# A change to a kernel

A Trainium2 kernel in raw Bass. Each change is traced through the code before it is run; then its result is given, and at the end why.

## The inputs

From the reference program:

~~~python
kernel_name = 'mk_perceiver_d1_seqx_r8_818b73'
~~~

The reference program's inputs, by name, type and shape:

~~~text
x: float32 [4, 128, 128]
ctx_1024: float32 [4, 2048, 128]
mask_BxS2_bk0: bool [4, 2048]
L0_xattn_ln_x_g: float32 [128]
L0_xattn_ln_x_b: float32 [128]
L0_xattn_ln_l_g: float32 [128]
L0_xattn_ln_l_b: float32 [128]
L0_xattn_q_gamma: float32 [64]
L0_xattn_k_gamma: float32 [64]
L0_xattn_W_q: float32 [128, 128]
L0_xattn_W_kv: float32 [128, 256]
L0_xattn_W_out: float32 [128, 128]
L0_xattn_b_out: float32 [128]
L0_attn_Wk: float32 [128, 128]
L0_attn_bk: float32 [128]
L0_attn_Wv: float32 [128, 128]
L0_attn_bv: float32 [128]
L0_attn_Wq: float32 [128, 128]
L0_attn_bq: float32 [128]
L0_attn_Wo: float32 [128, 128]
L0_attn_bo: float32 [128]
L0_ffn_gate_w: float32 [8, 128]
L0_ffn_weight: float32 [8, 128, 128]
~~~

## The kernel

This version passes the check below. Parts that the changes do not touch are left out, as marked.

~~~python
from contextlib import ExitStack
import concourse.bass as bass
import numpy as np
from concourse import mybir
ALU = mybir.AluOpType
ACT = mybir.ActivationFunctionType
F32 = mybir.dt.float32
U8 = mybir.dt.uint8
U32 = mybir.dt.uint32
AX = mybir.AxisListType
P = 128
B = 4
S2 = 2048
H = 2
DH = P // H
E = 8
TG = 4
TPB = S2 // P
GPB = TPB // TG
NG = B * GPB
LN_EPS = 1e-5
SSQ_MIN = DH * 1e-16
DECAY, LR = 0.99, 0.01
FIRST = dict(g_l=(0, 1), b_l=(1, 2), g_x=(2, 3), b_x=(3, 4), ident=(4, 132), cent=(132, 260), wq=(260, 388),
             wk=(388, 516), wv=(516, 644), wout=(644, 772))
LATER = dict(decay=(0, 128), wkT=(128, 256), wvT=(256, 384), wqT=(384, 512), woT=(512, 640), gate=(640, 648))
ROWS = dict(bk=(0, 128), bv=(128, 256), bq=(256, 384), e_last=(384, 512))
BCAST = dict(b_out=(0, 128), b_o=(128, 256), q_gamma=(256, 320), k_gamma=(320, 384), iota=(384, 392))
def build(nc, x, ctx_x, mask, first, later, rows, bcast, experts, out):
    ctx = ExitStack()
    with ctx:
        def sb(name, shape, dt=F32):
            return ctx.enter_context(nc.sbuf_tensor(name, shape, dt))
# ... lines 34 to 40 left out
        w2_ = {k: w2[:, a:z] for k, (a, z) in LATER.items()}
# ... lines 42 to 44 left out
        bc_ = {k: bc[:, a:z] for k, (a, z) in BCAST.items()}
        ident = w1_["ident"]
        wexp = sb("wexp", [P, E, P])
# ... lines 48 to 50 left out
        xres = sb("xres", [P, B, P])
        xmid = sb("xmid", [P, B, P])
        xctx = sb("xctx", [P, GPB, TG, P])
        zt = sb("zt", [P, GPB, TG, P])
        zT = sb("zT", [P, 2, TG, P])
        ksq = sb("ksq", [P, TG * P])
        sims = sb("sims", [P, 2, TG * H, P])
        prob = sb("prob", [P, GPB, TG, H * P])
# ... lines 59 to 61 left out
        vo = sb("vo", [P, 2, H, P + 1])
        gam = sb("gam", [P, H, DH])
        zl = sb("zl", [P, B, P])
        zlT = sb("zlT", [P, B, P])
        qksq = sb("qksq", [P, 2, B * P])
        qn = sb("qn", [P, B * H, DH])
        qg = sb("qg", [P, B, P])
        qT = sb("qT", [P, B, P])
        qw = sb("qw", [P, 2, B, H, P])
        siml = sb("siml", [P, B * H, P])
        probl = sb("probl", [P, B, H * P])
        y = sb("y", [P, 2, B, H, P])
        bst = sb("bst", [P, TG, 6])
        stt = sb("stt", [P, 6, TG])
        nb = sb("nb", [P, 12])
        nl = sb("nl", [P, 12])
        ny = sb("ny", [P, 12])
        nt = sb("nt", [P, 2, 12])
        nr = sb("nr", [P, 2, 12])
        rs = sb("rs", [P, 2, TG])
        nm = sb("nm", [P, 2, TG])
        mk = sb("mk", [P, 2, TG])
        qnb = sb("qnb", [P, 16])
        qnl = sb("qnl", [P, 16])
        qny = sb("qny", [P, 16])
        qnt = sb("qnt", [P, 2, 16])
        qnr = sb("qnr", [P, 16])
        w2t = sb("w2t", [P, 3, P])
        g2 = sb("g2", [P, 2, P])
        zT2 = sb("zT2", [P, B, P])
        uT = sb("uT", [P, B, P])
        att = sb("att", [P, B, P])
        v2 = sb("v2", [P, B, P])
# ... lines 95 to 101 stand in the diff
        dif = sb("dif", [P, B])
# ... lines 103 to 110 stand in the diff
        pS = [ps(f"pS{i}", [P, TG * H, P]) for i in range(2)]
        pY = ps("pY", [P, 512])
        SA, SB_ = pS[0][:, 0:4, :], pS[0][:, 4:8, :]
        SC, SD = pS[1][:, 0:4, :], pS[1][:, 4:8, :]
        s_x = sem("s_x_loaded")
        s_w1 = sem("s_first_weights_loaded")
        s_bc = sem("s_vectors_loaded")
        s_w2 = sem("s_later_weights_loaded")
        s_mask = sem("s_mask_loaded")
        s_exp_w = sem("s_expert_weights_loaded")
        s_ctx = [sem(f"s_context_loaded{i}") for i in range(GPB)]
        s_out = sem("s_out_stored")
        dv = sem("s_vector_step")
        s_maskf = sem("s_mask_float")
        s_amat = sem("s_a_ready")
        s_lnin = sem("s_latent_variance")
        s_lnout = sem("s_latent_rsqrt")
        s_zl = sem("s_latents_normalised")
        s_pe0 = sem("s_weight_products")
        s_wcopy = sem("s_weight_products_copied")
        s_lT = sem("s_latents_transposed")
        s_lTc = sem("s_latents_transposed_copied")
        s_qk = sem("s_q_and_k_of_latents")
        s_qksq = sem("s_q_and_k_squared")
        s_qnb = sem("s_q_and_k_sums")
        s_qny = sem("s_q_and_k_rsqrt")
        s_qg = sem("s_q_scaled")
        s_qT = sem("s_q_transposed")
        s_qTc = sem("s_q_transposed_copied")
        s_qw = sem("s_qw_product")
        s_qwc = sem("s_qw_copied")
        s_siml = sem("s_latent_scores")
        s_simlc = sem("s_latent_scores_scaled")
        s_probl = sem("s_latent_probs")
        s_yl = sem("s_latent_sums")
        s_ylc = sem("s_latent_sums_copied")
        s_lns = sem("s_group_scale_ready")
        s_z = sem("s_group_normalised")
        s_slot = sem("s_slot_free_for_pool")
        s_T = sem("s_group_transposed")
        s_Tc = sem("s_group_transposed_copied")
        s_K = sem("s_group_keys")
        s_Ksq = sem("s_group_keys_squared")
        s_nb = sem("s_group_sums_ready")
        s_ny = sem("s_group_rsqrt")
        s_S = sem("s_group_scores")
        s_Sc = sem("s_group_scores_scaled")
        s_P = sem("s_group_probs")
# ... lines 159 to 166 stand in the diff
        def run_steps(eng, step):
            for i in range(GPB):
                step(-1, i)
            with eng.Fori(0, B - 1) as b:
                for i in range(GPB):
                    step(b, i)
            for i in range(GPB):
                step(B - 1, i)
        @block.sync
        def _(sp):
            sp.dma_start(xin[:], x.rearrange("b s d -> s b d")).then_inc(s_x, 16)
            sp.dma_start(w1[:], first).then_inc(s_w1, 16)
            src = ctx_x.rearrange("b (p j t) d -> j p b (t d)", p=P, j=GPB)
            def load(b, i):
                if isinstance(b, int) and b < 0:
                    pass
                else:
                    sp.wait_ge(s_z, (TG + 1) * (GPB * b + i + 1))
                sp.dma_start(xctx[:, i, :, :].rearrange("p t d -> p (t d)"),
                             src[i, :, bass.ds(b + 1, 1), :].rearrange("p b n -> p (b n)")).then_inc(s_ctx[i], 16)
            for i in range(GPB):
                load(-1, i)
            sp.dma_start(w2[:], later).then_inc(s_w2, 16)
            with sp.Fori(0, B - 1) as b:
# ... lines 191 to 199 stand in the diff
            def step(b, i):
                if has(b, i, 4):
                    g4 = GPB * b + i + 4
                    pool.wait_ge(s_mask, 16)
                    pool.wait_ge(s_lns, g4 + 1)
                    if not (isinstance(b, int) and b < 0):
                        pool.wait_ge(s_PV, g4 + 1)
                    pool.sem_inc(s_slot, 1)
                    for t in range(TG):
                        nc.gpsimd.tensor_scalar(zt[:, i, t, 0:P - 1], xctx[:, i, t, 0:P - 1], rs[:, i % 2, t:t + 1],
# ... lines 210 to 215 stand in the diff
            act.dma_start(bc[:], bcast.partition_broadcast(P)).then_inc(s_bc, 16)
            act.dma_start(row[:], rows).then_inc(s_bc, 16)
            def rsqrt_guess(src, mid, dst, ready, done, n):
                act.wait_ge(ready, n)
                nc.scalar.activation(mid, src, ACT.Ln).then_inc(done, 1)
                act.wait_ge(done, 2 * n - 1)
                nc.scalar.activation(dst, mid, ACT.Exp, scale=-0.5).then_inc(done, 1)
            def copy(dst, src, ready, n, done):
                act.wait_ge(ready, n)
                nc.scalar.copy(dst, src).then_inc(done, 1)
            rsqrt_guess(qnb[:, 0:B], qnl[:, 0:B], qny[:, 0:B], s_lnin, s_lnout, 1)
            rsqrt_guess(qnb[:, 4:4 + B], qnl[:, 4:4 + B], qny[:, 4:4 + B], s_lnin, s_lnout, 2)
            copy(wproj[:], SA[:, 0:3, :], s_pe0, 1, s_wcopy)
            copy(wT[:].rearrange("p a b d -> p (a b) d"), SB_, s_pe0, 2, s_wcopy)
            copy(zlT[:], pT[:], s_lT, 1, s_lTc)
            for n in range(2):
                act.wait_ge(s_qk, n + 1)
                nc.scalar.activation(qksq[:, n, :], pK[n][:], ACT.Square).then_inc(s_qksq, 1)
            for h in range(H):
                copy(vo[:, :, h, 0:P], [SC, SD][h][:, 0:2, :], s_pe0, 3, s_wcopy)
            rsqrt_guess(qnb[:], qnl[:], qny[:], s_qnb, s_qny, 1)
            copy(qT[:], pT[:], s_qT, 1, s_qTc)
            for n in range(2 * H):
                copy(qw[:, n // H, :, n % H, :], [SA, SB_, SC, SD][n], s_qw, n + 1, s_qwc)
            copy(w2t[:], pK[0][:, 0:3 * P].rearrange("p (a d) -> p a d", a=3), s_pe0, 4, s_wcopy)
            copy(g2[:], pK[1][:, 0:2 * P].rearrange("p (a d) -> p a d", a=2), s_pe0, 5, s_wcopy)
            act.wait_ge(s_simlc, 1)
            nc.scalar.activation(probl[:].rearrange("p b n -> p (b n)"), siml[:].rearrange("p a n -> p (a n)"),
                                 ACT.Exp).then_inc(s_probl, 1)
            copy(y[:, 0].rearrange("p b h n -> p (b h) n"), pS[1][:], s_yl, 1, s_ylc)
            def step(b, i):
                g = GPB * b + i
                if has(b, i, 2):
                    act.wait_ge(s_K, g + 3)
                    if not (isinstance(b, int) and g + 2 < 1):
                        act.wait_ge(s_nb, g + 4)
                    nc.scalar.activation(ksq[:], pK[i % 2][:], ACT.Square).then_inc(s_Ksq, 1)
                if has(b, i, 1):
                    k = (i + 1) % GPB
                    act.wait_ge(s_Sc, g + 2)
                    act.wait_ge(s_PV, g + 2)
                    nc.scalar.activation(prob[:, k].rearrange("p t n -> p (t n)"),
                                         sims[:, k % 2].rearrange("p a n -> p (a n)"), ACT.Exp).then_inc(s_P, 1)
                if has(b, i, 2) or has(b, i, 4):
                    lo, hi = (0 if has(b, i, 2) else 8), (12 if has(b, i, 4) else 8)
                    n = g + 5
                    act.wait_ge(s_nb, n)
                    nc.scalar.activation(nl[:, lo:hi], nb[:, lo:hi], ACT.Ln).then_inc(s_ny, 1)
                    act.wait_ge(s_ny, 2 * n - 1)
                    nc.scalar.activation(ny[:, lo:hi], nl[:, lo:hi], ACT.Exp, scale=-0.5).then_inc(s_ny, 1)
                if has(b, i, 0) and i == GPB - 1:
                    act.wait_ge(s_PV, GPB + g + 1)
                    nc.scalar.copy(y[:, 1].rearrange("p b h n -> p b (h n)")[:, bass.ds(b, 1), :]
                                   .rearrange("p o n -> p (o n)"), pY[:, 0:H * P]).then_inc(s_Y, 1)
                if has(b, i, 3):
# ... lines 271 to 284 stand in the diff
            pe.sem_inc(s_PV, GPB)
            pe.sem_inc(s_Y, 1)
            pe.wait_ge(s_amat, 2)
            pe.wait_ge(s_w1, 16)
            mm(SA[:, 0, :], amat[:, 0, :], w1_["wq"])
            mm(SA[:, 1, :], amat[:, 0, :], w1_["wk"])
            mm(SA[:, 2, :], amat[:, 1, :], w1_["wk"]).then_inc(s_pe0, 1)
            am = amat[:].rearrange("p a d -> p (a d)")
            mm(SB_[:, 0:2, :].rearrange("p a d -> p (a d)"), w1_["wk"], am)
            mm(SB_[:, 2:4, :].rearrange("p a d -> p (a d)"), w1_["wv"], am).then_inc(s_pe0, 1)
            pe.wait_ge(s_zl, 2)
            for b in range(B):
                last = nc.tensor.transpose(pT[:, b, :], zl[:, b, :], ident)
            last.then_inc(s_lT, 1)
            pe.wait_ge(s_wcopy, 1)
            pe.wait_ge(s_lTc, 1)
            for n in range(2):
                for b in range(B):
                    last = mm(pK[n][:, b * P:(b + 1) * P], zlT[:, b, :], wproj[:, n, :])
                last.then_inc(s_qk, 1)
            pe.wait_ge(s_wcopy, 2)
            for a in range(2):
                for h in range(H):
                    r = slice(h * DH, (h + 1) * DH)
                    last = mm([SC, SD][h][:, a, :], wT[r, 1, a, :], w1_["wout"][r, :])
            last.then_inc(s_pe0, 1)
            pe.wait_ge(s_qg, 1)
            for b in range(B):
                last = nc.tensor.transpose(pT[:, b, :], qg[:, b, :], ident)
            last.then_inc(s_qT, 1)
            pe.wait_ge(s_qTc, 1)
            pe.wait_ge(s_wcopy, 4)
            for n in range(2 * H):
                a, h = n // H, n % H
                r = slice(h * DH, (h + 1) * DH)
                mm([SA, SB_, SC, SD][n].rearrange("p b d -> p (b d)"), wT[r, 0, a, :],
                   qT[r, :, :].rearrange("p b d -> p (b d)")).then_inc(s_qw, 1)
            pe.wait_ge(s_w2, 16)
            pe.wait_ge(s_bc, 32)
            pe.wait_ge(s_qg, 1)
            pe.wait_ge(s_qksq, 2)
            for n, (w, o) in enumerate((("wkT", "bk"), ("wvT", "bv"), ("wqT", "bq"))):
                mm(pK[0][:, n * P:(n + 1) * P], w2_[w], w1_["cent"], start=True, stop=False)
                last = mm(pK[0][:, n * P:(n + 1) * P], row_[o], row_["e_last"], start=False, stop=True)
            last.then_inc(s_pe0, 1)
            pe.wait_ge(s_wcopy, 5)
            mm(pK[1][:, 0:P], w2t[:, 2, :], w2t[:, 0, :])
            mm(pK[1][:, P:2 * P], w2t[:, 1, :], w2_["woT"]).then_inc(s_pe0, 1)
            pe.wait_ge(s_qwc, 4)
            for b in range(B):
                last = mm(pS[0][:, 2 * b:2 * b + 2, :].rearrange("p h n -> p (h n)"), zlT[:, b, :],
                          qw[:, 0, b].rearrange("p h n -> p (h n)"))
            last.then_inc(s_siml, 1)
            pe.wait_ge(s_probl, 1)
            for b in range(B):
                last = mm(pS[1][:, 2 * b:2 * b + 2, :].rearrange("p h n -> p (h n)"), zl[:, b, :], probl[:, b, :])
# ... lines 341 to 348 stand in the diff
                        pe.wait_ge(s_Y, b + 1)
                    for t in range(TG):
                        last = mm(pY[:, 0:H * P], zt[:, i, t, :], prob[:, i, t, :],
                                  start=(i == 0 and t == 0), stop=(i == GPB - 1 and t == TG - 1))
                    last.then_inc(s_PV, 1)
                if has(b, i, 2):
                    k = i % 2
                    pe.wait_ge(s_Tc, g + 3)
                    if not (isinstance(b, int) and g + 2 < 2):
                        pe.wait_ge(s_Ksq, g + 1)
                    for t in range(TG):
                        last = mm(pK[k][:, t * P:(t + 1) * P], zT[:, k, t, :], wproj[:, 2, :])
                    last.then_inc(s_K, 1)
                    if not (isinstance(b, int) and g + 2 < 2):
                        pe.wait_ge(s_Sc, g + 1)
                    q = qw[:, 1].rearrange("p b h n -> p b (h n)")[:, bass.ds(b + (i + 2) // GPB, 1), :]\
                        .rearrange("p o n -> p (o n)")
                    for t in range(TG):
                        last = mm(pS[k][:, 2 * t:2 * t + 2, :].rearrange("p h n -> p (h n)"), zT[:, k, t, :], q)
                    last.then_inc(s_S, 1)
                if has(b, i, 3):
                    pe.wait_ge(s_z, (TG + 1) * (g + 4))
                    if not (isinstance(b, int) and g + 3 < 1):
                        pe.wait_ge(s_Tc, g + 3)
                    for t in range(TG):
# ... lines 374 to 427 stand in the diff
                dve.wait_ge(dv, chain[0])
            def ln_terms(src, tmp, var, ln):
                for t in range(TG):
                    last = v.bn_stats(bst[:, t, :], src[:, t, :])
                ln(last)
                v.tensor_tensor(tmp[:, 0], bst[:, :, 1], bst[:, :, 4], ALU.add)
                ln(v.tensor_tensor(tmp[:, 1], bst[:, :, 1], bst[:, :, 4], ALU.subtract))
                v.scalar_tensor_tensor(tmp[:, 2], bst[:, :, 2], LN_EPS * P, bst[:, :, 5], ALU.add, ALU.add)
                ln(v.scalar_tensor_tensor(tmp[:, 3], tmp[:, 1], 0.25, tmp[:, 1], ALU.mult, ALU.mult))
                return v.scalar_tensor_tensor(var, tmp[:, 2], 1.0 / P, tmp[:, 3], ALU.mult, ALU.add)
            def newton(val, guess, tmp, dst, ln):
                ln(v.tensor_tensor(tmp[:, 0], guess, guess, ALU.mult))
                ln(v.scalar_tensor_tensor(tmp[:, 1], tmp[:, 0], -0.5, val, ALU.mult, ALU.mult))
                return v.scalar_tensor_tensor(dst, tmp[:, 1], 1.5, guess, ALU.add, ALU.mult)
            dve.wait_ge(s_w1, 16)
            for a, n in enumerate("lx"):
                link(v.tensor_scalar(amat[:, a, :], w1_["cent"], w1_["g_" + n], None, ALU.mult))
                v.tensor_copy(amat[:, a, P - 1:P], w1_["b_" + n]).then_inc(s_amat, 1)
                v.tensor_copy(vo[:, a, :, P], ident[:, P - 1:P].to_broadcast([P, H]))
            dve.wait_ge(s_x, 16)
            ln_terms(xin, stt[:, 0:4], qnb[:, 0:B], link).then_inc(s_lnin, 1)
            dve.wait_ge(s_lnin, 1)
            dve.wait_ge(s_lnout, 2)
            link(newton(qnb[:, 0:B], qny[:, 0:B], qnt[:, :, 0:B], qnr[:, 0:B], link))
            link(v.tensor_tensor(stt[:, 4], qnr[:, 0:B], qnr[:, 0:B], ALU.mult))
            v.tensor_scalar(qnb[:, 4:4 + B], stt[:, 4], -LN_EPS, 1.0 + LN_EPS, ALU.mult, ALU.add).then_inc(s_lnin, 1)
            dve.wait_ge(s_lnout, 4)
            dve.wait_ge(s_lnin, 2)
            link(newton(qnb[:, 4:4 + B], qny[:, 4:4 + B], qnt[:, :, 4:4 + B], qnr[:, 4:4 + B], link))
            link(v.tensor_tensor(stt[:, 5], qnr[:, 0:B], qnr[:, 4:4 + B], ALU.mult))
            link(v.scalar_tensor_tensor(stt[:, 4], stt[:, 0], -0.5, stt[:, 5], ALU.mult, ALU.mult))
            def normalise(dst, src, scale, offset, done):
                for b in range(B):
                    last = v.tensor_scalar(dst[:, b, :], src[:, b, :], scale[:, b:b + 1], offset[:, b:b + 1],
                                           ALU.mult, ALU.add)
                last.then_inc(done, 1)
            normalise(zl, xin, stt[:, 5], stt[:, 4], s_zl)
            dve.wait_ge(s_zl, 1)
            v.memset(zl[:, :, P - 1], 1.0).then_inc(s_zl, 1)
            dve.wait_ge(s_bc, 32)
            v.tensor_tensor(xres[:], xin[:], bc_["b_out"].rearrange("p (o d) -> p o d", o=1).to_broadcast([P, B, P]), ALU.add)
            link(v.scalar_tensor_tensor(gam[:], bc_["q_gamma"].rearrange("p (o d) -> p o d", o=1).to_broadcast([P, H, DH]),
                                   float(DH) ** 0.5,
                                   bc_["k_gamma"].rearrange("p (o d) -> p o d", o=1).to_broadcast([P, H, DH]),
                                   ALU.mult, ALU.mult))
# ... lines 473 to 476 left out
            link(v.tensor_reduce(qnb[:], qksq[:].rearrange("p a (n d) -> p (a n) d", d=DH), AX.X, ALU.add))
            v.tensor_scalar(qnb[:], qnb[:], SSQ_MIN, None, ALU.max).then_inc(s_qnb, 1)
            dve.wait_ge(s_qnb, 1)
            dve.wait_ge(s_qny, 2)
            link(newton(qnb[:], qny[:], qnt[:], qnr[:], link))
            link(v.tensor_tensor(qn[:], pK[0][:].rearrange("p (n d) -> p n d", d=DH),
                                 qnr[:, 0:8].rearrange("p (n o) -> p n o", o=1).to_broadcast([P, B * H, DH]), ALU.mult))
            v.tensor_tensor(qg[:], qn[:].rearrange("p (b h) d -> p b (h d)", b=B),
                            gam[:].rearrange("p (o h) d -> p o (h d)", o=1).to_broadcast([P, B, P]), ALU.mult)\
                .then_inc(s_qg, 1)
            dve.wait_ge(s_siml, 1)
            v.tensor_tensor(siml[:], pS[0][:],
                            qnr[:, 8:16].rearrange("p (n o) -> p n o", o=1).to_broadcast([P, B * H, P]), ALU.mult)\
                .then_inc(s_simlc, 1)
            base = chain[0]
            links = [0]
            LINKS = 10
            def step(b, i):
                g = GPB * b + i
                n = [0]
                def ln(ins):
                    n[0] += 1
                    ins.then_inc(dv, 1)
                    dve.wait_ge(dv, base + LINKS * (g + 4) + n[0])
                lns, keys = has(b, i, 4), has(b, i, 2)
                first_step = isinstance(b, int) and g == -4
                if lns:
                    dve.wait_ge(s_ctx[i], 16 * (b + 2))
                    if not first_step:
                        dve.wait_ge(s_ny, 2 * (g + 4))
                    last = ln_terms(xctx[:, i], stt[:, 0:4], nb[:, 8:12], ln)
                    if not keys:
                        last.then_inc(s_nb, 1)
                    else:
                        ln(last)
                if keys:
                    dve.wait_ge(s_Ksq, g + 3)
                    ln(v.tensor_reduce(nb[:, 0:8], ksq[:].rearrange("p (n d) -> p n d", d=DH), AX.X, ALU.add))
                    v.tensor_scalar(nb[:, 0:8], nb[:, 0:8], SSQ_MIN, None, ALU.max).then_inc(s_nb, 1)
                if lns or keys:
                    lo, hi = (0 if keys else 8), (12 if lns else 8)
                    dve.wait_ge(s_ny, 2 * (g + 5))
                    dve.wait_ge(s_nb, g + 5)
                    ln(newton(nb[:, lo:hi], ny[:, lo:hi], nt[:, :, lo:hi], nr[:, i % 2, lo:hi], ln))
                if lns:
                    if not (isinstance(b, int) and g + 4 < 2):
                        dve.wait_ge(s_z, (TG + 1) * (g + 3))
                    mg = maskf[:, bass.ds(b + 1, 1), i * TG:(i + 1) * TG].rearrange("p o t -> p (o t)")
                    v.tensor_copy(mk[:, i % 2, :], mg)
                    ln(v.tensor_tensor(rs[:, i % 2, :], nr[:, i % 2, 8:12], mg, ALU.mult))
                    v.scalar_tensor_tensor(nm[:, i % 2, :], stt[:, 0], -0.5, rs[:, i % 2, :], ALU.mult, ALU.mult)\
                        .then_inc(s_lns, 1)
                if keys:
                    dve.wait_ge(s_S, g + 3)
                    if not (isinstance(b, int) and g + 2 < 2):
                        dve.wait_ge(s_P, g + 1)
                    v.tensor_tensor(sims[:, i % 2], pS[i % 2][:],
                                    nr[:, i % 2, 0:8].rearrange("p (n o) -> p n o", o=1).to_broadcast([P, TG * H, P]),
                                    ALU.mult).then_inc(s_Sc, 1)
                assert n[0] <= LINKS
# ... lines 537 to 596 stand in the diff
    a = {k.replace("L0_", ""): np.ascontiguousarray(v) for k, v in inputs.items()}
    eye = np.eye(P, dtype=np.float32)
    cent = eye.copy()
    cent[P - 1, :] = -1.0
    cent[:, P - 1] = 0.0
    t = np.arange(P)
    lag = t[None, :] - 1 - t[:, None]
    decay = np.where(lag >= 0, LR * DECAY ** np.maximum(lag, 0).astype(np.float64), 0.0).astype(np.float32)
    e_last = eye[P - 1]
    wkv = a["xattn_W_kv"]
    first = np.concatenate([a["xattn_ln_l_g"][:, None], a["xattn_ln_l_b"][:, None], a["xattn_ln_x_g"][:, None],
                            a["xattn_ln_x_b"][:, None], eye, cent, a["xattn_W_q"], wkv, a["xattn_W_out"]], axis=1)
    later = np.concatenate([decay, a["attn_Wk"].T, a["attn_Wv"].T, a["attn_Wq"].T, a["attn_Wo"].T,
                            a["ffn_gate_w"].T], axis=1)
    rows = np.concatenate([a["attn_bk"], a["attn_bv"], a["attn_bq"], e_last])[None]
    bcast = np.concatenate([a["xattn_b_out"], a["attn_bo"], a["xattn_q_gamma"], a["xattn_k_gamma"],
                            np.arange(E, dtype=np.float32)])
    arrays = {"x": a["x"], "ctx": a["ctx_1024"], "mask": a["mask_BxS2_bk0"], "first": first,
              "later": later, "rows": rows, "bcast": bcast, "experts": a["ffn_weight"]}
    arrays = {k: np.ascontiguousarray(v) for k, v in arrays.items()}
    nc = bacc.Bacc("TRN2", target_bir_lowering=False, num_devices=1)
    args = [nc.dram_tensor(k, v.shape, mybir.dt.from_np(v.dtype), kind="ExternalInput").ap() for k, v in arrays.items()]
    out = nc.dram_tensor("out", (B, P, P), F32, kind="ExternalOutput").ap()
    build(nc, *args, out)
    return run(nc, [arrays], core_ids=[0]).results[0]["out"]
~~~

## The check

Each version is built for the chip and then run in the instruction-level simulator with its race detector on. The run must end, and the outputs must be finite and agree with the reference within bounds. A version can fail by a data race, a semaphore race, a deadlock, NaN or inf, wrong values, a read of memory that it has not written, or a refusal by the build. The simulator fills memory that was never written with NaN and refuses most reads of bytes that still belong to an earlier tile.

## Change 1, to the kernel above

~~~diff
--- before.py
+++ after.py
@@ -95,7 +95,7 @@
         den = sb("den", [P, B, H])
         xl3 = sb("xl3", [P, B, P])
         zT3 = sb("zT3", [P, B, P])
-        logit = sb("logit", [P, B, E])
+        mv = sb("mv", [P, B, 2])
         top = sb("top", [P, B, 8])
         topi = sb("topi", [P, B, 8], U32)
         topf = sb("topf", [P, B, 2])
@@ -103,8 +103,10 @@
         ex = sb("ex", [P, B])
         wt2 = sb("wt2", [P, B, 2])
         ex1 = sb("ex1", [P, B])
-        we0 = sb("we0", [P, B, E])
+        hot = sb("hot", [P, B, 2, E])
+        hotw = sb("hotw", [P, B, 2, E])
         we = sb("we", [P, B, E])
+        wex = sb("wex", [P, 2, E, P])
         acc = sb("acc", [P, B, 2, P])
         pT = ps("pT", [P, TG, P])
         pK = [ps(f"pK{i}", [P, TG * P]) for i in range(2)]
@@ -159,8 +161,18 @@
         s_PV = sem("s_group_summed")
         s_Y = sem("s_batch_sums_copied")
         s_t = {n: sem("s_tail_" + n) for n in
-               ("o", "var1", "rsq1", "z2", "T2", "T2c", "u", "uc", "sv", "att", "v2", "y2", "var2", "rsq2",
-                "z3", "T3", "T3c", "logit", "dif", "exp", "e", "acc")}
+               ("o", "res", "bo", "var1", "rsq1", "off1", "z2", "T2", "T2c", "u", "uc", "s", "v", "att", "v2", "y2",
+                "var2", "rsq2", "off2", "z3", "T3", "T3c", "logit", "logc", "dif", "exp", "we", "e", "scaled",
+                "sum", "acc")}
+        PARTS = [(0, B - 1), (B - 1, B)]
+        EXPERT_ORDER = [0, 2, 1, 3]
+        o_banks = [pT[:].rearrange("p t d -> p (t d)"), pK[0][:, :], pK[1][:, :]]
+        def o_at(b, h):
+            if b < B - 1:
+                return o_banks[b][:, h * (P + 1):(h + 1) * (P + 1)]
+            return [SA, SB_][h].rearrange("p a n -> p (a n)")[:, 0:P + 1]
+        e_banks = [[SA, SB_], [SC, SD], [p[:].rearrange("p (e h) -> p e h", h=P) for p in pK],
+                   [pT[:], pY[:].rearrange("p (e h) -> p e h", h=P)]]
         block = ctx.enter_context(nc.Block())
         def has(b, i, k):
             return not isinstance(b, int) or 0 <= GPB * b + i + k < NG
@@ -191,9 +203,11 @@
                 for i in range(GPB):
                     load(b, i)
             sp.dma_start(wexp[:], experts.rearrange("e d h -> d e h")).then_inc(s_exp_w, 16)
-            sp.wait_ge(s_t["acc"], B)
-            sp.dma_start(out.rearrange("b s d -> s b d"), xmid[:]).then_inc(s_out, 16)
-            sp.wait_ge(s_out, 16)
+            for n in range(2):
+                sp.wait_ge(s_t["acc"], 2 * n + 2)
+                sp.dma_start(out[2 * n:2 * n + 2].rearrange("b s d -> s b d"), xmid[:, 2 * n:2 * n + 2, :])\
+                    .then_inc(s_out, 16)
+            sp.wait_ge(s_out, 32)
         @block.gpsimd
         def _(pool):
             pool.dma_start(mask8[:], mask.rearrange("b (p t) -> p b t", p=P)).then_inc(s_mask, 16)
@@ -210,6 +224,12 @@
                                                 nm[:, i % 2, t:t + 1], ALU.mult, ALU.add).then_inc(s_z, 1)
                     nc.gpsimd.tensor_copy(zt[:, i, :, P - 1], mk[:, i % 2, :]).then_inc(s_z, 1)
             run_steps(pool, step)
+            pool.wait_ge(s_bc, 32)
+            for n, (lo, hi) in enumerate(PARTS):
+                pool.wait_ge(s_t["res"], n + 1)
+                nc.gpsimd.tensor_tensor(xmid[:, lo:hi, :], xres[:, lo:hi, :],
+                                        bc_["b_o"].rearrange("p (o d) -> p o d", o=1).to_broadcast([P, hi - lo, P]),
+                                        ALU.add).then_inc(s_t["bo"], 1)
         @block.scalar
         def _(act):
             act.preload_act_table_set("natural_log_exp_and_others")
@@ -271,14 +291,43 @@
                     act.wait_ge(s_T, g + 4)
                     nc.scalar.copy(zT[:, (i + 1) % 2], pT[:]).then_inc(s_Tc, 1)
             run_steps(act, step)
-            rsqrt_guess(qnb[:, 0:B], qnl[:, 0:B], qny[:, 0:B], s_t["var1"], s_t["rsq1"], 1)
-            copy(zT2[:], pT[:], s_t["T2"], 1, s_t["T2c"])
-            copy(uT[:].rearrange("p b s -> p (b s)"), pK[0][:], s_t["u"], 1, s_t["uc"])
-            copy(v2[:].rearrange("p b s -> p (b s)"), pK[1][:], s_t["sv"], 2, s_t["v2"])
-            rsqrt_guess(qnb[:, 0:B], qnl[:, 0:B], qny[:, 0:B], s_t["var2"], s_t["rsq2"], 1)
-            copy(zT3[:], pT[:], s_t["T3"], 1, s_t["T3c"])
+            def part_rsqrt(ready, done, n):
+                lo, hi = PARTS[n]
+                rsqrt_guess(qnb[:, lo:hi], qnl[:, lo:hi], qny[:, lo:hi], s_t[ready], s_t[done], n + 1)
+            def part_normalise(dst, offset, done, cols, n):
+                act.wait_ge(s_t[offset], n + 1)
+                for b in range(*PARTS[n]):
+                    last = nc.scalar.activation(dst[:, b, 0:cols], xres[:, b, 0:cols], ACT.Identity,
+                                                bias=stt[:, 4, b:b + 1], scale=qnr[:, b:b + 1])
+                last.then_inc(s_t[done], 1)
+            def part_copy(dst, src, ready, done, n):
+                lo, hi = PARTS[n]
+                copy(dst[:, lo:hi, :], src[:, lo:hi, :], s_t[ready], n + 1, s_t[done])
+            u_bank, v_bank = [p[:].rearrange("p (b s) -> p b s", b=B) for p in pK]
+            part_rsqrt("var1", "rsq1", 0)
+            part_normalise(zl, "off1", "z2", P - 1, 0)
+            part_copy(zT2, pT, "T2", "T2c", 0)
+            part_rsqrt("var1", "rsq1", 1)
+            part_copy(uT, u_bank, "u", "uc", 0)
+            part_normalise(zl, "off1", "z2", P - 1, 1)
+            part_copy(v2, v_bank, "v", "v2", 0)
+            part_copy(zT2, pT, "T2", "T2c", 1)
+            part_copy(uT, u_bank, "u", "uc", 1)
+            part_copy(v2, v_bank, "v", "v2", 1)
+            part_rsqrt("var2", "rsq2", 0)
+            part_normalise(xl3, "off2", "z3", P, 0)
+            part_copy(zT3, pT, "T3", "T3c", 0)
+            part_rsqrt("var2", "rsq2", 1)
+            part_normalise(xl3, "off2", "z3", P, 1)
+            part_copy(zT3, pT, "T3", "T3c", 1)
             act.wait_ge(s_t["dif"], 1)
             nc.scalar.activation(ex[:], dif[:], ACT.Exp).then_inc(s_t["exp"], 1)
+            act.wait_ge(s_t["we"], 1)
+            for b in (2, 3):
+                act.wait_ge(s_t["e"], EXPERT_ORDER.index(b) + 1)
+                for e in range(E):
+                    nc.scalar.activation(wex[:, b - 2, e, :], e_banks[b][e // 4][:, e % 4, :], ACT.Copy,
+                                         scale=we[:, b, e:e + 1]).then_inc(s_t["scaled"], 1)
         @block.tensor
         def _(pe):
             mm = nc.tensor.matmul
@@ -341,8 +390,22 @@
             last.then_inc(s_yl, 1)
             pe.wait_ge(s_ylc, 1)
             pe.wait_ge(s_wcopy, 6)
+            def early_outputs():
+                pe.wait_ge(s_Y, B)
+                pe.wait_ge(s_Tc, NG)
+                pe.wait_ge(s_Ksq, NG)
+                pe.wait_ge(s_Sc, NG - 1)
+                for b in range(B - 1):
+                    for h in range(H):
+                        mm(o_at(b, h), y[:, 0, b, h, :], vo[:, 0, h, :], start=True, stop=False)
+                        last = mm(o_at(b, h), y[:, 1, b, h, :], vo[:, 1, h, :], start=False, stop=True)
+                    last.then_inc(s_t["o"], 1)
+                for h in range(H):
+                    mm(o_at(B - 1, h), y[:, 0, B - 1, h, :], vo[:, 0, h, :], start=True, stop=False)
             def step(b, i):
                 g = GPB * b + i
+                if isinstance(b, int) and b == B - 1 and i == GPB - 2:
+                    early_outputs()
                 if has(b, i, 0):
                     pe.wait_ge(s_P, g + 1)
                     if i == 0:
@@ -374,54 +437,68 @@
                         last = nc.tensor.transpose(pT[:, t, :], zt[:, (i + 3) % GPB, t, :], ident)
                     last.then_inc(s_T, 1)
             run_steps(pe, step)
-            bank = [pK[0][:, :], pK[1][:, :], SA.rearrange("p a n -> p (a n)"), SB_.rearrange("p a n -> p (a n)")]
             pe.wait_ge(s_Y, B + 1)
-            pe.wait_ge(s_Ksq, NG)
-            pe.wait_ge(s_Sc, NG)
-            for b in range(B):
-                for h in range(H):
-                    o = bank[b][:, h * (P + 1):(h + 1) * (P + 1)]
-                    mm(o, y[:, 0, b, h, :], vo[:, 0, h, :], start=True, stop=False)
-                    last = mm(o, y[:, 1, b, h, :], vo[:, 1, h, :], start=False, stop=True)
-                last.then_inc(s_t["o"], 1)
-            pe.wait_ge(s_t["z2"], 2)
-            for b in range(B):
-                last = nc.tensor.transpose(pT[:, b, :], zl[:, b, :], ident)
-            last.then_inc(s_t["T2"], 1)
-            pe.wait_ge(s_t["T2c"], 1)
-            mm(pK[0][:], g2[:, 0, :], zT2[:].rearrange("p b s -> p (b s)")).then_inc(s_t["u"], 1)
-            pe.wait_ge(s_t["uc"], 1)
-            for b in range(B):
-                last = mm(pS[0][:, b, :], zT2[:, b, :], uT[:, b, :])
-            last.then_inc(s_t["sv"], 1)
-            for b in range(B):
-                last = mm(pK[1][:, b * P:(b + 1) * P], zT2[:, b, :], g2[:, 1, :])
-            last.then_inc(s_t["sv"], 1)
-            pe.wait_ge(s_t["att"], 1)
-            pe.wait_ge(s_t["v2"], 1)
-            for b in range(B):
-                last = mm(pS[1][:, b, :], att[:, b, :], v2[:, b, :])
-            last.then_inc(s_t["y2"], 1)
-            pe.wait_ge(s_t["z3"], 1)
-            for b in range(B):
-                last = nc.tensor.transpose(pT[:, b, :], xl3[:, b, :], ident)
-            last.then_inc(s_t["T3"], 1)
-            pe.wait_ge(s_t["T3c"], 1)
-            for b in range(B):
-                last = mm(pY[:, b * E:(b + 1) * E], zT3[:, b, :], w2_["gate"])
-            last.then_inc(s_t["logit"], 1)
-            pe.wait_ge(s_exp_w, 16)
-            for b in range(B):
-                if b >= 2:
-                    pe.wait_ge(s_t["acc"], b - 1)
+            for h in range(H):
+                last = mm(o_at(B - 1, h), y[:, 1, B - 1, h, :], vo[:, 1, h, :], start=False, stop=True)
+            last.then_inc(s_t["o"], 1)
+            for n, (lo, hi) in enumerate(PARTS):
+                cols = slice(lo * P, hi * P)
+                pe.wait_ge(s_t["z2"], n + 1)
+                for b in range(lo, hi):
+                    last = nc.tensor.transpose(pT[:, b, :], zl[:, b, :], ident)
+                last.then_inc(s_t["T2"], 1)
+                pe.wait_ge(s_t["T2c"], n + 1)
+                mm(pK[0][:, cols], g2[:, 0, :], zT2[:].rearrange("p b s -> p (b s)")[:, cols]).then_inc(s_t["u"], 1)
+                for b in range(lo, hi):
+                    last = mm(pK[1][:, b * P:(b + 1) * P], zT2[:, b, :], g2[:, 1, :])
+                last.then_inc(s_t["v"], 1)
+                pe.wait_ge(s_t["uc"], n + 1)
+                for b in range(lo, hi):
+                    last = mm(SC[:, b, :], zT2[:, b, :], uT[:, b, :])
+                last.then_inc(s_t["s"], 1)
+            for n, (lo, hi) in enumerate(PARTS):
+                pe.wait_ge(s_t["att"], n + 1)
+                pe.wait_ge(s_t["v2"], n + 1)
+                for b in range(lo, hi):
+                    last = mm(SD[:, b, :], att[:, b, :], v2[:, b, :])
+                last.then_inc(s_t["y2"], 1)
+            def experts_of(b):
                 for k in range(2):
-                    last = mm(pS[b % 2][:, 4 * k:4 * k + 4, :].rearrange("p e h -> p (e h)"), zT3[:, b, :],
+                    last = mm(e_banks[b][k].rearrange("p e h -> p (e h)"), zT3[:, b, :],
                               wexp[:, 4 * k:4 * k + 4, :].rearrange("p e h -> p (e h)"))
                 last.then_inc(s_t["e"], 1)
+            pe.wait_ge(s_exp_w, 16)
+            for n, (lo, hi) in enumerate(PARTS):
+                pe.wait_ge(s_t["z3"], n + 1)
+                for b in range(lo, hi):
+                    last = nc.tensor.transpose(pT[:, b, :], xl3[:, b, :], ident)
+                last.then_inc(s_t["T3"], 1)
+                pe.wait_ge(s_t["T3c"], n + 1)
+                for b in range(lo, hi):
+                    last = mm(pY[:, b * E:(b + 1) * E], zT3[:, b, :], w2_["gate"])
+                last.then_inc(s_t["logit"], 1)
+                if n == 0:
+                    experts_of(0)
+                    experts_of(2)
+            experts_of(1)
+            pe.wait_ge(s_t["logc"], 1)
+            experts_of(3)
+            for b in (2, 3):
+                for e in range(E):
+                    n = E * (b - 2) + e + 1
+                    pe.wait_ge(s_t["scaled"], max(n, 4) if b == 2 else n)
+                    last = mm(pK[b - 2][:, 0:P], ident, wex[:, b - 2, e, :], start=e == 0, stop=e == E - 1)
+                last.then_inc(s_t["sum"], 1)
         @block.vector
         def _(dve):
             v = nc.vector
             chain = [0]
+            def mark(ins):
+                chain[0] += 1
+                ins.then_inc(dv, 1)
+                return chain[0]
+            def need(n):
+                dve.wait_ge(dv, n)
             def link(ins):
                 chain[0] += 1
                 ins.then_inc(dv, 1)
@@ -537,60 +614,98 @@
                 dve.sem_inc(dv, LINKS - n[0])
             run_steps(dve, step)
             chain[0] = base + LINKS * (NG + 4)
-            bank = [pK[0][:, :], pK[1][:, :], SA.rearrange("p a n -> p (a n)"), SB_.rearrange("p a n -> p (a n)")]
+            def residual(n):
+                batches = range(*PARTS[n])
+                count = {}
+                for b in batches:
+                    dve.wait_ge(s_t["o"], b + 1)
+                    for h in range(H):
+                        count[b, h] = mark(v.reciprocal(den[:, b, h:h + 1], o_at(b, h)[:, P:P + 1]))
+                for b in batches:
+                    need(count[b, 1])
+                    count[b] = mark(v.scalar_tensor_tensor(xmid[:, b, :], o_at(b, 0)[:, 0:P], den[:, b, 0:1],
+                                                           xres[:, b, :], ALU.mult, ALU.add))
+                for b in batches:
+                    need(count[b])
+                    last = v.scalar_tensor_tensor(xres[:, b, :], o_at(b, 1)[:, 0:P], den[:, b, 1:2], xmid[:, b, :],
+                                                  ALU.mult, ALU.add)
+                last.then_inc(s_t["res"], 1)
+                dve.wait_ge(s_t["res"], n + 1)
+            def layer_norm(k, n):
+                lo, hi = PARTS[n]
+                for b in range(lo, hi):
+                    last = v.bn_stats(bst[:, b, :], xres[:, b, :])
+                link(last)
+                for b in range(lo, hi):
+                    last = v.bn_aggr(mv[:, b, :], bst[:, b, :])
+                link(last)
+                v.tensor_scalar(qnb[:, lo:hi], mv[:, lo:hi, 1], LN_EPS, None, ALU.add).then_inc(s_t[f"var{k}"], 1)
+                dve.wait_ge(s_t[f"var{k}"], n + 1)
+                dve.wait_ge(s_t[f"rsq{k}"], 2 * n + 2)
+                link(newton(qnb[:, lo:hi], qny[:, lo:hi], qnt[:, :, lo:hi], qnr[:, lo:hi], link))
+                v.scalar_tensor_tensor(stt[:, 4, lo:hi], mv[:, lo:hi, 0], -1.0, qnr[:, lo:hi], ALU.mult, ALU.mult)\
+                    .then_inc(s_t[f"off{k}"], 1)
+            def attention_scores(n):
+                lo, hi = PARTS[n]
+                dve.wait_ge(s_t["s"], n + 1)
+                v.tensor_tensor(att[:, lo:hi, :], SC[:, lo:hi, :],
+                                w2_["decay"].rearrange("p (o d) -> p o d", o=1).to_broadcast([P, hi - lo, P]),
+                                ALU.mult).then_inc(s_t["att"], 1)
+            def second_residual(n):
+                lo, hi = PARTS[n]
+                dve.wait_ge(s_t["y2"], n + 1)
+                dve.wait_ge(s_t["bo"], n + 1)
+                dve.wait_ge(s_t["z2"], n + 1)
+                link(v.tensor_tensor(xres[:, lo:hi, :], xmid[:, lo:hi, :], SD[:, lo:hi, :], ALU.add))
+            residual(0)
+            layer_norm(1, 0)
+            residual(1)
+            layer_norm(1, 1)
+            attention_scores(0)
+            attention_scores(1)
+            second_residual(0)
+            layer_norm(2, 0)
+            second_residual(1)
+            layer_norm(2, 1)
+            dve.wait_ge(s_t["logit"], 2)
+            logit = pY[:, 0:B * E].rearrange("p (b e) -> p b e", b=B)
+            count = [mark(v.max(top[:, b, :], logit[:, b, :])) for b in range(B)]
             for b in range(B):
-                dve.wait_ge(s_t["o"], b + 1)
-                o = bank[b][:, 0:H * (P + 1)].rearrange("p (h n) -> p h n", h=H)
-                link(v.reciprocal(den[:, b, :], o[:, :, P]))
-                link(v.scalar_tensor_tensor(xmid[:, b, :], o[:, 0, 0:P], den[:, b, 0:1], xres[:, b, :], ALU.mult, ALU.add))
-                link(v.scalar_tensor_tensor(xres[:, b, :], o[:, 1, 0:P], den[:, b, 1:2], xmid[:, b, :], ALU.mult, ALU.add))
-            def layer_norm(src, dst, var_sem, rsq_sem, done):
-                ln_terms(src, stt[:, 0:4], qnb[:, 0:B], link).then_inc(var_sem, 1)
-                dve.wait_ge(var_sem, 1)
-                dve.wait_ge(rsq_sem, 2)
-                link(newton(qnb[:, 0:B], qny[:, 0:B], qnt[:, :, 0:B], qnr[:, 0:B], link))
-                link(v.scalar_tensor_tensor(stt[:, 4], stt[:, 0], -0.5, qnr[:, 0:B], ALU.mult, ALU.mult))
-                normalise(dst, src, qnr, stt[:, 4], done)
-            layer_norm(xres, zl, s_t["var1"], s_t["rsq1"], s_t["z2"])
-            dve.wait_ge(s_t["z2"], 1)
-            v.memset(zl[:, :, P - 1], 1.0).then_inc(s_t["z2"], 1)
-            link(v.tensor_tensor(xmid[:], xres[:], bc_["b_o"].rearrange("p (o d) -> p o d", o=1).to_broadcast([P, B, P]), ALU.add))
-            dve.wait_ge(s_t["sv"], 1)
-            v.tensor_tensor(att[:], pS[0][:, 0:B, :],
-                            w2_["decay"].rearrange("p (o d) -> p o d", o=1).to_broadcast([P, B, P]), ALU.mult)\
-                .then_inc(s_t["att"], 1)
-            dve.wait_ge(s_t["y2"], 1)
-            link(v.tensor_tensor(xres[:], xmid[:], pS[1][:, 0:B, :], ALU.add))
-            layer_norm(xres, xl3, s_t["var2"], s_t["rsq2"], s_t["z3"])
-            dve.wait_ge(s_t["logit"], 1)
-            link(v.tensor_copy(logit[:], pY[:, 0:B * E].rearrange("p (b e) -> p b e", b=B)))
-            for b in range(B):
-                last = v.max(top[:, b, :], logit[:, b, :])
-            link(last)
-            for b in range(B):
+                need(count[b])
                 last = v.max_index(topi[:, b, :], top[:, b, :], logit[:, b, :])
-            link(last)
+            last.then_inc(s_t["logc"], 1)
             v.tensor_tensor(dif[:], top[:, :, 1], top[:, :, 0], ALU.subtract).then_inc(s_t["dif"], 1)
+            dve.wait_ge(s_t["logc"], 1)
             link(v.tensor_copy(topf[:], topi[:, :, 0:2]))
+            v.tensor_tensor(hot[:].rearrange("p b k e -> p (b k) e"),
+                            bc_["iota"].rearrange("p (o e) -> p o e", o=1).to_broadcast([P, B * 2, E]),
+                            topf[:].rearrange("p b (k o) -> p (b k) o", o=1).to_broadcast([P, B * 2, E]), ALU.is_equal)
             dve.wait_ge(s_t["exp"], 1)
             link(v.tensor_scalar(ex1[:], ex[:], 1.0, None, ALU.add))
             link(v.reciprocal(wt2[:, :, 0], ex1[:]))
             link(v.tensor_tensor(wt2[:, :, 1], ex[:], wt2[:, :, 0], ALU.mult))
-            for b in range(B):
-                v.tensor_scalar(we0[:, b, :], bc_["iota"], topf[:, b, 0:1], wt2[:, b, 0:1], ALU.is_equal, ALU.mult)
-                last = v.tensor_scalar(we[:, b, :], bc_["iota"], topf[:, b, 1:2], wt2[:, b, 1:2], ALU.is_equal, ALU.mult)
-            link(last)
-            link(v.tensor_tensor(we[:], we[:], we0[:], ALU.add))
-            for b in range(B):
-                dve.wait_ge(s_t["e"], b + 1)
-                src = xres[:, b, :]
-                for e in range(E):
+            link(v.tensor_tensor(hotw[:].rearrange("p b k e -> p (b k) e"), hot[:].rearrange("p b k e -> p (b k) e"),
+                                 wt2[:].rearrange("p b (k o) -> p (b k) o", o=1).to_broadcast([P, B * 2, E]), ALU.mult))
+            v.tensor_tensor(we[:], hotw[:, :, 0, :], hotw[:, :, 1, :], ALU.add).then_inc(s_t["we"], 1)
+            dve.wait_ge(s_t["we"], 1)
+            dve.wait_ge(s_t["bo"], 2)
+            dve.wait_ge(s_t["e"], EXPERT_ORDER.index(1) + 1)
+            src = [xres[:, b, :] for b in range(2)]
+            for e in range(E):
+                for b in range(2):
+                    if e > 0:
+                        need(count[b])
                     dst = xmid[:, b, :] if e == E - 1 else acc[:, b, e % 2, :]
-                    last = v.scalar_tensor_tensor(dst, pS[b % 2][:, e, :], we[:, b, e:e + 1], src, ALU.mult, ALU.add)
+                    last = v.scalar_tensor_tensor(dst, e_banks[b][e // 4][:, e % 4, :], we[:, b, e:e + 1], src[b],
+                                                  ALU.mult, ALU.add)
                     if e < E - 1:
-                        link(last)
-                    src = dst
-                last.then_inc(s_t["acc"], 1)
+                        count[b] = mark(last)
+                    else:
+                        last.then_inc(s_t["acc"], 1)
+                    src[b] = dst
+            for b in (2, 3):
+                dve.wait_ge(s_t["sum"], b - 1)
+                v.tensor_tensor(xmid[:, b, :], xres[:, b, :], pK[b - 2][:, 0:P], ALU.add).then_inc(s_t["acc"], 1)
 def kernel(**inputs):
     import concourse.bacc as bacc
     from concourse.bass_utils import run_bass_kernel_spmd as run
~~~

### Trace

1. The diff, in order.
   - Buffers: `logit` and `we0` go; `mv`, `hot`, `hotw`, `wex` come.
   - Semaphores: the `s_t` list is rewritten. New names are `PARTS = [(0,3),(3,4)]`, `EXPERT_ORDER`, `o_banks`, `o_at` and `e_banks`.
   - Sync: two output DMAs, gated on `acc` 2 and 4.
   - Pool: a tail adds `b_o` into `xmid`.
   - Scalar: the tail runs per part, normalises into `zl`/`xl3`, and scales the expert outputs of batches 2 and 3 into `wex`.
   - Tensor: `early_outputs` before step g=14, the tail by parts, and an identity sum into `pK`.
   - Vector: `mark`/`need`, and the tail by parts.

2. `early_outputs`. GPB = 4 and NG = 16; the call comes at b=3, i=2, g=14.
   - `s_Y` starts at 1, so `wait_ge(s_Y, 4)` means batches 0..2 are copied. The third copy is at g=11, already reachable.
   - `s_Tc` 16: the last transpose is issued at g=12, so pT is free.
   - `s_Ksq` 16: the last keys are at g=13, so both pK banks are free.
   - `s_Sc` 15: group 14 went to `pS[0]` (i=0 at g=12), so SA and SB are free, while group 15 is still in `pS[1]`.
   - None of these needs PE work after this point, so no cycle forms.

3. Is the batch 3 accumulation disturbed while it is open? It starts in SA (h=0) and SB (h=1), one bank each. Steps 14 and 15 issue only pY matmuls, since g+2 is already 16. Nothing sets start in SA or SB before the second half. Inside pT, pK0 and pK1 the h=1 start follows a finished h=0 group. The partial sums survive.

4. `residual(0)` reads pT, pK0 and pK1 after `o` 1, 2 and 3. PE reuses pT only after `z2` 1, which follows `off1` 1, which follows the DVE's wait on `res` 1. Those reads are over. The `dv` count resumes at base + 10·20, for the 20 steps. Six marks, then `need(count[0,1])` = +2: increments of one in-order engine, so +2 is the second reciprocal.

5. Pool, `xmid` and `xres`. Pool writes `xmid[0:3]` after `res` 1, by which time the DVE has finished reading it. `second_residual` waits for `bo` and for `z2` (the scalar engine's read of `xres`) before it overwrites `xres`. The `z2` wait also protects `qnr` and `stt[:,4]` from `layer_norm(2, n)`. Column P-1 of `zl` still holds the 1.0 of the first memset, as only 0:P-1 is rewritten. Each has a writer and an order.

6. Deadlock in the tail? The ACT order is var1(0), z2(0), T2c(0), var1(1), uc(0), z2(1), v2(0), T2c(1), uc(1), v2(1). PE supplies T2(0), u, v, s(0) after uc 1, then T2(1) after z2 2. The DVE reaches `layer_norm(1, 1)` without needing `s`. All waits are fed.

7. Bank sharing between parts; each bank now holds both parts' columns.
   - pT: part 1's transpose comes after PE waited on `T2c` 1, the reader of part 0. Closed.
   - pK0: part 1's `u` follows the wait on `uc` 1. Closed.
   - pK1: part 1's `v` follows `T2c` 2, and ACT issued the `v2(0)` copy before that copy; its queue is FIFO. Closed.

8. SC. PE writes `SC[:, 3, :]` after `uc` 2. The DVE reads `SC[:, 0:3, :]` in `attention_scores(0)` after `s` 1. Does anything make PE wait for that read? Going back: `uc` 2, `u` 2, `T2c` 2, `z2` 2, `off1` 2. The last is incremented in `layer_norm(1, 1)`, which stands before `attention_scores(0)` on the DVE. `att` 1 is first waited on in the later PE loop. So a write and a read of one bank are unordered, though the PE chain is long and the read usually wins.

9. SD, the same question with less slack.
   - PE: `wait_ge(att, 1)`, `v2` 1, matmuls to `SD[:, 0:3, :]`, `y2` to 1; then `wait_ge(att, 2)`, `v2` 2, and the matmul to `SD[:, 3, :]`.
   - DVE: `attention_scores(0)`, `attention_scores(1)` (`att` to 2), then `second_residual(0)`, which waits on `y2` 1, `bo` 1 and `z2` 1 and reads `SD[:, 0:3, :]`.
   - `att` 2 is incremented before that read, and no PE wait covers the read. Both become ready together once `att` reaches 2 and `y2` reaches 1.
   - `SD = pS[1][:, 4:8, :]` is 4·128·4 = 2048 bytes, one bank, over all 128 partitions. The columns are disjoint, yet the Trainium skill's PSUM page says a TensorE write and a VectorE read of one bank and quadrant at once collide even on disjoint columns, and asks for guarding by bank. The finding stands.

10. The remaining places. Logits go to pY; the DVE reads only after `logit` 2, and `experts_of(3)` overwrites pY after `logc`, counted on the last `max_index`. `experts_of(1)` takes SC and SD after `z3` 2, hence after `second_residual(1)`. The DVE's `e` 3 covers batches 0 and 1 in order [0,2,1,3]. The identity sum for batch 2 waits for `scaled` 4, so all four reads of pK0 precede its write; for batch 3, n ≥ 9 covers pK1. `acc` 2 means batches 0 and 1, and `s_out` ends at 32. Each vector instruction has one PSUM tensor input, and Pool touches only SBUF.

11. Weighing. Data flow, counts and progress hold. The exposed place is the part split of the SC and SD banks: PE writes column block 3 with nothing ordering it against the DVE's read of blocks 0..2, and in SD the two become ready at nearly the same moment. The forecast is a PSUM bank conflict reported as a data race, in SD or SC; the residual doubt is whether the detector counts disjoint columns of one bank.

Verdict before the run: it fails with a data race (chance of passing: 30 in 100).

### Result

The version failed with a data race.

~~~text
PsumBankConflict: PSUM bank conflict (core 0): PE WRITE(pS1) and the earlier DVE READ(pS1) both use PSUM bank 5, partitions 0-31, and nothing orders them: the earlier instruction is DVE instruction #370 and engine PE is only synchronized with DVE instructions through #369.
Prior Instruction I-1463 : DVE TensorTensor wait:S[s_tail_s]>=1 out=[dt.float32@att_set:[[512, 128], [1, 384]]] in=[dt.float32@pS1_set:[[1024, 128], [1, 384]], dt.float32@w2_set:[[648, 128], [0, 3], [1, 128]]] op=AluOpType.mult  update:S[s_tail_att]++1
Current Instruction I-806 :  PE Matmult wait:S[s_tail_uc]>=2 out=[dt.float32@pS1_set+384:[[1024, 128], [1, 128]]] in=[dt.float32@uT_set+384:[[512, 128], [1, 128]], dt.float32@zT2_set+384:[[512, 128], [1, 128]]] start_tensor_calc=True stop_tensor_calc=True tile_size=(128, 128) tile_position=(0, 0)  update:S[s_tail_s]++1
~~~

## Trying a fix

Step 8 found this fault: DVE #370 is `attention_scores(0)` reading `SC[:, 0:3, :]` (384 columns, bank 5); PE's `pS1_set+384` write is part 1, held only by `s_tail_uc` 2. Step 9's SD has the same gap. Each later write needs the earlier read's completion.

~~~diff
--- before.py
+++ after.py
@@ -454,4 +454,6 @@
                 last.then_inc(s_t["v"], 1)
                 pe.wait_ge(s_t["uc"], n + 1)
+                if n > 0:
+                    pe.wait_ge(s_t["att"], n)
                 for b in range(lo, hi):
                     last = mm(SC[:, b, :], zT2[:, b, :], uT[:, b, :])
@@ -460,4 +462,6 @@
                 pe.wait_ge(s_t["att"], n + 1)
                 pe.wait_ge(s_t["v2"], n + 1)
+                if n > 0:
+                    pe.wait_ge(s_t["var2"], n)
                 for b in range(lo, hi):
                     last = mm(SD[:, b, :], att[:, b, :], v2[:, b, :])
~~~

`att` 1 completes the SC read, and `var2` 1 follows the linked SD read, so both part 1 writes come later. No cycle forms: `att` 1 needs only `s` 1, and `var2` 1 needs `y2` 1, `bo` 1 and `z2` 1, all supplied without the delayed writes. No count changes. The remaining risk is a fault hidden later in the tail, in the expert sums or the values, which were not reached before the stop. Chance of passing: 84 in 100.

The patched version passed the check.

The pass bears out the `att` wait for SC and the `var2` wait for SD together; neither was tested alone or run on a chip. The patch cures both and gives up some overlap: `var2` 1 also holds PE for part 0's statistics. The forecast errs in "`att` 1 needs only `s` 1" (`layer_norm(1, 1)` comes first) and "all supplied without the delayed writes": PE reaches `y2` 1 after the delayed SC write, and `var2` 1 also needs that write's `s` 2, since `attention_scores(1)` precedes `second_residual(0)`. There is still no cycle, because that write waits only on earlier work.

## Why change 1 failed

The rule comes from the Trainium skill's PSUM page: a TensorE write and a VectorE read of one bank and quadrant at once collide even at disjoint columns. Before the change, PE wrote all batches' scores before the first `sv` increment and all batches' `y2` products before the `y2` increment, and the DVE read each only after that, so neither bank had a second part to collide.

On a chip.
A run would go wrong if the two overlap in time (not run): the page reports error 1004 and wrong reads.

The trace in hindsight. Step 8 decided it, by walking PE's waits back to `off1` 2. It softened this with "the read usually wins", a guess about timing that orders nothing. Step 9 found the like SD pair, which the message does not show; the patched version orders that too. Step 11 left open "in SD or SC"; the checker stopped at SC.

Step 7 holds as well: its waits order the reuse of pT, pK0 and pK1.

The result settles the doubt whether disjoint columns of one bank count: they do.

To carry over. When a tail is split into parts that share a PSUM bank and quadrant, check that part 1's write is ordered after the other engine's read of part 0, directly or through a chain of other waits, even where the columns are disjoint.
